# A change to a kernel

A Trainium2 kernel in raw Bass. Each change is traced through the code before it is run; then its result is given, and at the end why.

## The inputs

From the reference program:

~~~python
kernel_name = 'mk_macaron_d1_jaxref_r4_95fe4b'
~~~

The reference program's inputs, by name, type and shape:

~~~text
L0_attn_x: float32 [8, 1024, 256]
L0_attn_ln_g: float32 [256]
L0_attn_ln_b: float32 [256]
L0_attn_Wq: float32 [256, 256]
L0_attn_bq: float32 [256]
L0_attn_Wk: float32 [256, 256]
L0_attn_bk: float32 [256]
L0_attn_Wv: float32 [256, 256]
L0_attn_bv: float32 [256]
L0_attn_Wp: float32 [256, 256]
L0_attn_Wo: float32 [256, 256]
L0_attn_bo: float32 [256]
L0_attn_u_bias: float32 [16, 16]
L0_attn_v_bias: float32 [16, 16]
L0_ffn_weight: float32 [256, 256]
L0_ffn_aux_weight1: float32 [256, 256]
L0_ffn_aux_weight2: float32 [256, 256]
L0_ffn_bias: float32 [256]
~~~

## The kernel

This version passes the check below. Parts that the changes do not touch are left out, as marked.

~~~python
from contextlib import ExitStack
import concourse.bass as bass
from concourse import mybir
F32 = mybir.dt.float32
ALU = mybir.AluOpType
ACT = mybir.ActivationFunctionType
P = 128
B, S, D, H = 8, 1024, 256, 16
DH = D // H
C = D // P
EPS = 1e-5
SCALE = DH ** -0.5
STRIP = 32
GAPS = 4
HALF = S // 2
TILES = S // P
UNITS = H * B
NT = UNITS * TILES
BODY = 2 * TILES
LEAD = 8
READ_LAG = 4
RING = 8
PITCH = S + 1
QUAD = 4
VW = 32
GROUP = 4
ROWS = GROUP * P
GROUPS = B * S // ROWS
HEAD_RING, X1_RING, X2_RING = 3, 4, 5
X_RING = 5
BIAS_LOADS, VECTOR_LOADS = 4, 14
QK_STORES = 5 * C
def at_once(eng, sem, value):
    eng.wait_ge(sem, value)
    eng.nop(nofuse=True)
def broadcast_groups(row, n=GROUP):
    return row.unsqueeze(1).to_broadcast([P, n, D])
def row_stats(eng, src, stats):
    for t in range(GROUP):
        ins = eng.bn_stats(stats[:, t, :], src[:, t, :])
    return ins
def row_moments(eng, stats, moments):
    for t in range(GROUP):
        ins = eng.bn_aggr(moments[:, t, :], stats[:, t, :])
    return ins
def normal_rows(eng, src, moments, scale, out):
    for t in range(GROUP):
        ins = eng.tensor_scalar(out[:, t, :], src[:, t, :], moments[:, t, 0:1], scale[:, t:t + 1],
                                ALU.subtract, ALU.mult)
    return ins
def turn_rows(eng, bank0, src, ident):
    for c in range(C):
        for t in range(GROUP):
            ins = eng.transpose(bank0[:, c, t * P:(t + 1) * P], src(t, c), ident[:, :])
    return ins
def rows_times(eng, banks, xT, w):
    for t in range(GROUP):
        for c in range(C):
            ins = eng.matmul(banks[:, t // 2, (t % 2) * D:(t % 2 + 1) * D],
                             xT[:, c, t * P:(t + 1) * P], w[:, c, :], start=(c == 0), stop=(c == C - 1))
    return ins
def front_phase(nc, keep, a):
    with ExitStack() as ctx:
        def sb(name, shape, dt=F32):
            return ctx.enter_context(nc.sbuf_tensor("fr_" + name, shape, dt))
        def ring(n, name, shape, dt=F32):
            return [sb(f"{name}{k}", shape, dt) for k in range(n)]
        def sem(name):
            return ctx.enter_context(nc.semaphore("fr_" + name))
        def sems(n, name):
            return [sem(f"{name}{k}") for k in range(n)]
        w_ffn, aux1, aux2 = (sb(n, [P, C, D]) for n in ("w_ffn", "aux1", "aux2"))
        wq_rows, wk_rows, wp_rows, w_pos = (sb(n, [P, C, D]) for n in ("wq_rows", "wk_rows", "wp_rows", "w_pos"))
        pe_T = sb("pe_T", [P, C, S])
        turned_w = sb("turned_w", [P, 2, C, D])
        aux12 = sb("aux12", [P, C, D])
        ln_b_rep = sb("ln_b_rep", [P, C, P])
        cols = sb("cols", [P, 6, C])
        bv_row = sb("bv_row", [P, D])
        bq_k = sb("bq_k", [P, 2, C])
        pos = sb("pos", [P, C, S])
        zeros = sb("zeros", [P, 2 * TILES])
        ffn_in, bias_in, vectors_in, pos_w_in, score_zero, pos_out, pos_keys_in = (
            sem(n) for n in ("ffn_in", "bias_in", "vectors_in", "pos_w_in", "score_zero", "pos_out", "pos_keys_in"))
        (qk_dealt, pos_dealt, pos_blank, w_turned, w_copied, aux_mm, aux_copied, w3_mm, w3_copied, zeroed, halved, ln_b_spread, bias_mm, bq_k_ready,
         qkv_scaled, pos_mm, pos_copied) = (
            sem(n) for n in ("qk_dealt", "pos_dealt", "pos_blank", "w_turned", "w_copied", "aux_mm", "aux_copied", "w3_mm", "w3_copied", "zeroed", "halved",
                             "ln_b_spread", "bias_mm", "bq_k_ready", "qkv_scaled", "pos_mm", "pos_copied"))
        LN_G, LN_B, BQ, BK, U, V = range(6)
        x = ring(X_RING, "x", [P, GROUP, D])
        x1, x1_bo, z1, z2, act_in = (ring(2, n, [P, GROUP, D]) for n in ("x1", "x1_bo", "z1", "z2", "act_in"))
        z1T, z2T = ring(2, "z1T", [P, C, ROWS]), ring(2, "z2T", [P, C, ROWS])
        (stats1, moments1, variance1, scale1), (stats2, moments2, variance2, scale2) = (
            (ring(2, f"stats{n}_", [P, GROUP, 6]), ring(2, f"moments{n}_", [P, GROUP, 2]),
             ring(2, f"variance{n}_", [P, GROUP]), ring(2, f"scale{n}_", [P, GROUP])) for n in (1, 2))
        qk = ring(2, "qk", [P, 3, C, ROWS])
        values = ring(2, "values", [P, H * P])
        ps_a, ps_b = (ctx.enter_context(nc.psum_tensor(f"fr_ps_{n}", [P, 2, 512], F32)) for n in ("a", "b"))
        ps_qk = ctx.enter_context(nc.psum_tensor("fr_ps_qk", [P, 4, 512], F32))
        x_in, x1_out, qk_out, v_out = sems(X_RING, "x_in"), sems(2, "x1_out"), sems(2, "qk_out"), sems(2, "v_out")
        stats1_ready, moments1_ready, variance1_ready, scale1_ready, z1_ready = (
            sem(n + "1_ready") for n in ("stats", "moments", "variance", "scale", "z"))
        stats2_ready, moments2_ready, variance2_ready, scale2_ready, z2_ready = (
            sem(n + "2_ready") for n in ("stats", "moments", "variance", "scale", "z"))
        (turned1, zT1, ffn, biased, tanhed, x1_ready, x1_bo_ready, turned2, zT2, qk_mm, q_copied, k_copied,
         v_mm, v_copied) = (
            sem(n) for n in ("turned1", "zT1", "ffn", "biased", "tanhed", "x1_ready", "x1_bo_ready", "turned2",
                             "zT2", "qk_mm", "q_copied", "k_copied", "v_mm", "v_copied"))
        rows = a["L0_attn_x"].rearrange("b (g t p) d -> p (b g) t d", p=P, t=GROUP)
        x1_rows = a["x1"].rearrange("(g t p) d -> p g t d", p=P, t=GROUP)
        value_rows = a["values"].rearrange("(b h) p n -> b p h n", b=B)
        block = ctx.enter_context(nc.Block())
        def real(g):
            return 0 <= g < GROUPS
        def chunks(w):
            return w.rearrange("(c p) n -> p c n", p=P)
        def by_feature(v):
            return v.rearrange("(c p) -> p c", p=P)
        def dealt(w):
            return w.rearrange("p (h c d) -> p c h d", c=C, d=DH // C)
        steps = range(-4, GROUPS + 1)
        @block.sync
        def _(sp):
            def load(g):
                sp.dma_start(x[g % X_RING][:, :, :], rows[:, g, :, :]).then_inc(x_in[g % X_RING], 16)
            load(0)
            for dst, src in ((w_ffn, "L0_ffn_weight"), (aux1, "L0_ffn_aux_weight1"), (aux2, "L0_ffn_aux_weight2")):
                sp.dma_start(dst[:, :, :], chunks(a[src])).then_inc(ffn_in, 16)
            load(1)
            sp.dma_start(wp_rows[:, :, :], chunks(a["L0_attn_Wp"])).then_inc(pos_w_in, 16)
            sp.dma_start(pe_T[:, :, :], chunks(a["pe_T"])).then_inc(pos_w_in, 16)
            load(2)
            load(3)
            load(4)
            sp.wait_ge(zeroed, 1)
            with nc.allow_non_contiguous_dma(reason="the zero column"):
                sp.dma_start(a["scores"].rearrange("n (t p c) -> p (n t) c", p=P, c=PITCH)[:, :, 0], zeros[:, :])\
                    .then_inc(score_zero, 16)
            for g in steps:
                if g == 0:
                    sp.wait_ge(pos_copied, 1)
                    for c in range(C):
                        sp.dma_start(a["pos_rows"][:, c * DH // C:(c + 1) * DH // C, :], pos[:, c, :])\
                            .then_inc(pos_out, 16)
                if g == 3:
                    sp.wait_ge(pos_out, 16 * C)
                    sp.wait_ge(pos_blank, 1)
                    for n in range(2):
                        first = (2 + n) * STRIP
                        sp.dma_start(keep["pos_keys"][first:first + STRIP:2, :].rearrange("d (h m) -> d h m", h=H),
                                     a["pos_rows"].rearrange("h d m -> d h m")[:, :, n * HALF:(n + 1) * HALF])\
                            .then_inc(pos_keys_in, 16)
# ... lines 153 to 157 left out
                if real(g - 1):
# ... lines 159 to 164 left out
                    sp.wait_ge(q_copied, g)
                    for o, slot in ((0, b * H + 1), (1, b * H)):
                        for c in range(C):
                            for strip in (2 * o, 2 * o + 1):
                                sp.dma_start(a["queries"][slot:slot + H, strip, c * half:(c + 1) * half,
                                                          k * ROWS:(k + 1) * ROWS], qk[k][:, o, c, :])\
                                    .then_inc(qk_out[k], 16)
# ... lines 172 to 184 left out
        def _(pe):
            def turn_weights():
                pe.wait_ge(ffn_in, 16 * 4)
                for k, w in enumerate((w_ffn, aux1)):
                    for c in range(C):
                        for r in range(C):
                            ins = pe.transpose(ps_qk[:, k, c * D + r * P:c * D + (r + 1) * P],
                                               w[:, r, c * P:(c + 1) * P], keep["ident"][:, :])
                ins.then_inc(w_turned, 1)
            def second_third():
                pe.wait_ge(w_copied, 1)
                for r in range(C):
                    for k in range(C):
                        ins = pe.matmul(ps_qk[:, 2, r * D:(r + 1) * D], turned_w[:, 1, k, r * P:(r + 1) * P],
                                        aux2[:, k, :], start=(k == 0), stop=(k == C - 1))
                ins.then_inc(aux_mm, 1)
            def biases():
                pe.wait_ge(ln_b_spread, 1)
                pe.wait_ge(qk_dealt, 1)
                for k in range(C):
                    pe.matmul(ps_b[:, 0, 0:D], ln_b_rep[:, k, :], keep["wv"][:, k, :], start=(k == 0),
                              stop=(k == C - 1))
                for i, w in enumerate(("wq", "wk")):
                    for c in range(C):
                        for k in range(C):
                            ins = pe.matmul(ps_b[:, 1, 2 * i + c:2 * i + c + 1], keep[w][:, k, c * P:(c + 1) * P],
                                            cols[:, LN_B, k:k + 1], start=(k == 0), stop=(k == C - 1))
                ins.then_inc(bias_mm, 1)
            def whole_ffn():
                pe.wait_ge(aux_copied, 1)
                for r in range(C):
                    for k in range(C):
                        ins = pe.matmul(ps_qk[:, 3, r * D:(r + 1) * D], turned_w[:, 0, k, r * P:(r + 1) * P],
                                        aux12[:, k, :], start=(k == 0), stop=(k == C - 1))
                ins.then_inc(w3_mm, 1)
            def positions():
                pe.wait_ge(pos_dealt, 1)
                pe.wait_ge(w3_copied, 1)
                for c in range(C):
                    for n in range(2):
                        for k in range(C):
                            ins = pe.matmul(ps_qk[:, 2 * c + n, :], w_pos[:, k, c * P:(c + 1) * P],
                                            pe_T[:, k, n * 512:(n + 1) * 512], start=(k == 0), stop=(k == C - 1))
                ins.then_inc(pos_mm, 1)
# ... lines 229 to 231 left out
            for g in steps:
# ... lines 233 to 236 left out
                if real(g + 3):
                    pe.wait_ge(z1_ready, g + 4)
                    if real(g - 2):
                        pe.wait_ge(v_copied, g - 1)
                    elif real(g + 2):
                        pe.wait_ge(zT1, g + 3)
                    turn_rows(pe, ps_a, lambda t, f: z1[(g + 3) % 2][:, t, f * P:(f + 1) * P], keep["ident"])\
                        .then_inc(turned1, 1)
                if real(g + 2):
                    pe.wait_ge(zT1, g + 3)
                    if real(g):
                        pe.wait_ge(zT2, g + 1)
                    elif real(g + 1):
                        pe.wait_ge(biased, g + 2)
                    rows_times(pe, ps_b, z1T[g % 2], keep["w3"]).then_inc(ffn, 1)
                if real(g - 1):
                    if real(g + 3):
                        pe.wait_ge(zT1, g + 4)
                    elif real(g - 2):
                        pe.wait_ge(v_copied, g - 1)
                    rows_times(pe, ps_a, z2T[(g - 1) % 2], keep["wv"]).then_inc(v_mm, 1)
                if g == -1:
                    positions()
                if real(g + 1):
                    pe.wait_ge(z2_ready, g + 2)
                    if real(g + 2):
                        pe.wait_ge(biased, g + 3)
                    else:
                        pe.wait_ge(zT2, g + 1)
                    turn_rows(pe, ps_b, lambda t, f: z2[(g + 1) % 2][:, t, f * P:(f + 1) * P], keep["ident"])\
                        .then_inc(turned2, 1)
                if real(g):
                    pe.wait_ge(zT2, g + 1)
                    if g == 0:
                        pe.wait_ge(pos_copied, 1)
                        pe.wait_ge(qkv_scaled, 1)
                    else:
                        pe.wait_ge(q_copied, g)
                        pe.wait_ge(k_copied, g)
# ... lines 276 to 282 left out
        def _(act):
            act.dma_start(keep["ident"][:, :], a["ident"]).then_inc(ffn_in, 16)
            with nc.allow_non_contiguous_dma(reason="vectors of 256 by feature"):
                act.dma_start(cols[:, LN_B, :], by_feature(a["L0_attn_ln_b"])).then_inc(bias_in, 16)
                for w, src in ((keep["wv"], "L0_attn_Wv"), (wq_rows, "L0_attn_Wq"), (wk_rows, "L0_attn_Wk")):
                    act.dma_start(w[:, :, :], chunks(a[src])).then_inc(bias_in, 16)
                act.dma_start(cols[:, LN_G, :], by_feature(a["L0_attn_ln_g"])).then_inc(vectors_in, 16)
                act.dma_start(bv_row[:, :], a["L0_attn_bv"].partition_broadcast(P)).then_inc(vectors_in, 16)
# ... lines 291 to 296 left out
            act.dma_start(keep["wo"][:, :, :], chunks(a["L0_attn_Wo"])).then_inc(vectors_in, 16)
            for dst, src in ((keep["b_ffn"], "L0_ffn_bias"), (keep["bo"], "L0_attn_bo")):
                act.dma_start(dst[:, :], a[src].partition_broadcast(P)).then_inc(vectors_in, 16)
            act.dma_start(keep["fold"][:, :], a["fold"]).then_inc(vectors_in, 16)
            act.wait_ge(w_turned, 1)
# ... lines 302 to 305 left out
            for g in steps:
# ... lines 307 to 320 left out
                if real(g - 1):
# ... lines 322 to 325 left out
                    for o in range(2):
                        for f in range(C):
                            ins = act.activation(
                                qk[k][:, o, f, :].rearrange("p (t u g) -> p t g u", u=P // GAPS, g=GAPS),
                                ps_qk[:, f, :].rearrange("p (t g u) -> p t g u", u=P // GAPS, g=GAPS),
                                ACT.Identity, bias=keep["b_qk"][:, o, f:f + 1])
                    ins.then_inc(q_copied, 1)
# ... lines 333 to 345 left out
        def _(dve):
            def copy_keys(g):
                k = g % 2
                dve.wait_ge(qk_mm, g + 1)
                if g > 1:
                    dve.wait_ge(qk_out[k], 16 * QK_STORES * (g // 2))
                for f in range(C):
                    ins = dve.tensor_scalar(qk[k][:, 2, f, :], ps_qk[:, 2 + f, :], keep["b_qk"][:, 2, f:f + 1], None,
                                            ALU.add)
                ins.then_inc(k_copied, 1)
            def statistics1(g):
                dve.wait_ge(x_in[g % X_RING], 16 * (g // X_RING + 1))
                row_stats(dve, x[g % X_RING], stats1[g % 2]).then_inc(stats1_ready, 1)
                at_once(dve, stats1_ready, g + 1)
                row_moments(dve, stats1[g % 2], moments1[g % 2]).then_inc(moments1_ready, 1)
                dve.wait_ge(moments1_ready, g + 1)
                dve.tensor_scalar(variance1[g % 2][:, :], moments1[g % 2][:, :, 1], EPS, None, ALU.add)\
                    .then_inc(variance1_ready, 1)
            def normalise1(g):
                dve.wait_ge(scale1_ready, g + 1)
                if real(g - 2):
                    dve.wait_ge(turned1, g - 1)
                normal_rows(dve, x[g % X_RING], moments1[g % 2], scale1[g % 2], z1[g % 2]).then_inc(z1_ready, 1)
            def add_bias(g):
                dve.wait_ge(ffn, g + 1)
                dve.tensor_tensor(act_in[g % 2][:, :, :], ps_b[:, :, :].rearrange("p a (t d) -> p (a t) d", d=D),
                                  broadcast_groups(keep["b_ffn"][:, :]), ALU.add).then_inc(biased, 1)
            def residual(g):
                dve.wait_ge(tanhed, g + 1)
                dve.scalar_tensor_tensor(x1[g % 2][:, :, :].rearrange("p t d -> p (t d)"),
                                         act_in[g % 2][:, :, :].rearrange("p t d -> p (t d)"), 0.5,
                                         x[g % X_RING][:, :, :].rearrange("p t d -> p (t d)"), ALU.mult, ALU.add)\
                    .then_inc(x1_ready, 1)
            def copy_values(g):
                b, k = g // 2, g % 2
                dve.wait_ge(v_mm, g + 1)
                if b > 1:
                    dve.wait_ge(v_out[b % 2], 16 * (b // 2))
                dst = values[b % 2][:, :].rearrange("p (h t d) -> p t h d", h=H, d=DH)
                dve.tensor_tensor(dst[:, k * GROUP:(k + 1) * GROUP, :, :],
                                  ps_a[:, :, :].rearrange("p a (t h d) -> p (a t) h d", h=H, d=DH),
                                  broadcast_groups(keep["bv"][:, :]).rearrange("p t (h d) -> p t h d", d=DH),
                                  ALU.add).then_inc(v_copied, 1)
            def statistics2(g):
                dve.wait_ge(x1_ready, g + 1)
                row_stats(dve, x1[g % 2], stats2[g % 2]).then_inc(stats2_ready, 1)
                at_once(dve, stats2_ready, g + 1)
                row_moments(dve, stats2[g % 2], moments2[g % 2]).then_inc(moments2_ready, 1)
                dve.wait_ge(moments2_ready, g + 1)
                dve.tensor_scalar(variance2[g % 2][:, :], moments2[g % 2][:, :, 1], 1.0 + EPS, EPS * EPS, ALU.mult,
                                  ALU.add).then_inc(variance2_ready, 1)
            def add_bo(g):
                if g > 1:
                    dve.wait_ge(x1_out[g % 2], 16 * (g // 2))
                dve.tensor_tensor(x1_bo[g % 2][:, :, :], x1[g % 2][:, :, :], broadcast_groups(keep["bo"][:, :]),
                                  ALU.add).then_inc(x1_bo_ready, 1)
            def normalise2(g):
                dve.wait_ge(scale2_ready, g + 1)
                if real(g - 2):
                    dve.wait_ge(turned2, g - 1)
                normal_rows(dve, x1[g % 2], moments2[g % 2], scale2[g % 2], z2[g % 2]).then_inc(z2_ready, 1)
            def spread_ln_b():
                dve.wait_ge(bias_in, 16 * BIAS_LOADS)
                for c in range(C):
                    ins = dve.tensor_copy(ln_b_rep[:, c, :], cols[:, LN_B, c:c + 1].to_broadcast([P, P]))
                ins.then_inc(ln_b_spread, 1)
                for w, src in (("wq", wq_rows), ("wk", wk_rows)):
                    for kk in range(C):
                        ins = dve.tensor_copy(keep[w][:, kk, :].rearrange("p (c h d) -> p c h d", c=C, h=H),
                                              dealt(src[:, kk, :]))
                ins.then_inc(qk_dealt, 1)
            def biases():
                dve.wait_ge(bias_mm, 1)
                dve.wait_ge(vectors_in, 16 * VECTOR_LOADS)
                dve.tensor_tensor(keep["bv"][:, :], ps_b[:, 0, 0:D], bv_row[:, :], ALU.add)
                dve.tensor_tensor(bq_k[:, :, :].rearrange("p i c -> p (i c)"), ps_b[:, 1, 0:4],
                                  cols[:, BQ:BK + 1, :].rearrange("p i c -> p (i c)"), ALU.add).then_inc(bq_k_ready, 1)
                dve.wait_ge(bq_k_ready, 1)
                dve.tensor_tensor(keep["b_qk"][:, 0, :], bq_k[:, 0, :], cols[:, U, :], ALU.add)
                dve.tensor_tensor(keep["b_qk"][:, 1, :], bq_k[:, 0, :], cols[:, V, :], ALU.add)
                dve.tensor_copy(keep["b_qk"][:, 2, :], bq_k[:, 1, :])
                for w in ("wq", "wk", "wv"):
                    for c in range(C):
                        ins = dve.tensor_scalar(keep[w][:, c, :], keep[w][:, c, :], cols[:, LN_G, c:c + 1], None,
                                                ALU.mult)
                ins.then_inc(qkv_scaled, 1)
            dve.memset(keep["minus_half"][:, :], -0.5).then_inc(halved, 1)
            dve.memset(zeros[:, :], 0.0).then_inc(zeroed, 1)
            for g in steps:
                if g == -3:
                    spread_ln_b()
                if g == -2:
                    biases()
                if real(g - 1):
                    copy_keys(g - 1)
                if real(g + 4):
                    statistics1(g + 4)
                if real(g + 2):
                    add_bias(g + 2)
                if real(g + 4):
                    normalise1(g + 4)
                if real(g + 2):
                    residual(g + 2)
                if real(g - 1):
                    copy_values(g - 1)
                if real(g + 2):
                    statistics2(g + 2)
                    add_bo(g + 2)
                    normalise2(g + 2)
        @block.gpsimd
        def _(pool):
            pool.memset(keep["pos_keys"][P // 2:P, :], 0.0).then_inc(pos_blank, 1)
            pool.wait_ge(halved, 1)
            pool.wait_ge(pos_blank, 1)
            for g in steps:
                if real(g + 4):
                    pool.wait_ge(variance1_ready, g + 5)
                    pool.tensor_tensor(scale1[g % 2][:, :], variance1[g % 2][:, :], keep["minus_half"][:, :], ALU.pow)\
                        .then_inc(scale1_ready, 1)
                if real(g + 2):
                    pool.wait_ge(variance2_ready, g + 3)
                    pool.tensor_tensor(scale2[g % 2][:, :], variance2[g % 2][:, :], keep["minus_half"][:, :], ALU.pow)\
                        .then_inc(scale2_ready, 1)
def attention_phase(nc, keep, a):
    with ExitStack() as ctx:
        def sb(name, shape, dt=F32):
            return ctx.enter_context(nc.sbuf_tensor("at_" + name, shape, dt))
        def psum(name, shape):
            return ctx.enter_context(nc.psum_tensor("at_" + name, shape, F32))
        def sem(name):
            return ctx.enter_context(nc.semaphore("at_" + name))
        def sems(name, n):
            return [sem(f"{name}{k}") for k in range(n)]
        pos_out = sb("pos_out", [P, RING, S])
        pos_in = sb("pos_in", [P, RING, S])
        neg_max = sb("neg_max", [P, RING])
        prob = [sb(f"prob{k}", [P, TILES, QUAD * P]) for k in range(2)]
        left = [sb(f"left{k}", [P, S]) for k in range(2)]
        right = [sb(f"right{k}", [P, HALF]) for k in range(2)]
        v_in = [sb(f"v_in{k}", [P, P]) for k in range(2)]
        v_aug = [sb(f"v_aug{k}", [P, TILES, VW]) for k in range(2)]
        head_T = sb("head_T", [P, P])
        inverse = sb("inverse", [P, QUAD])
        head = [sb(f"head{k}", [P, TILES * DH]) for k in range(2)]
        ps_pos, ps_con, ps_turn = (psum(n, [P, 2, 512]) for n in ("ps_pos", "ps_con", "ps_turn"))
        ps_pv, ps_head = psum("ps_pv", [P, P]), psum("ps_head", [P, QUAD, VW])
        written, read = sems("written", RING), sems("read", RING)
        q_in, k_in, vals_in, head_out = (sems(n, 2) for n in ("q_in", "k_in", "vals_in", "head_out"))
        first_in, p_ready = sem("first_in"), sem("p_ready")
        (pos_mm, pos_copied, con_mm, scored, shifted, turned, exped, pv_mm, pv_copied, head_mm, inverted,
         normed, v_ready, cleared, blanked) = (
            sem(n) for n in ("pos_mm", "pos_copied", "con_mm", "scored", "shifted", "turned", "exped",
                             "pv_mm", "pv_copied", "head_mm", "inverted", "normed", "v_ready", "cleared", "blanked"))
        class Tile:
            def __init__(self, r, t):
                self.r, self.t = r, t
                self.unit_in_body, self.i = t // TILES, t % TILES
                self.slot, self.side = t % RING, self.unit_in_body % 2
            def count(self, each=1, add=0):
                return self.r * (BODY * each) + (self.t * each + add)
            def rounds(self, n, add=0):
                return self.r * (16 * BODY // n) + 16 * (self.t // n + add)
            def units(self, each=1, add=0):
                return self.r * (2 * each) + (self.unit_in_body * each + add)
            def quads(self, add=0):
                return self.r * (BODY // QUAD) + (self.t // QUAD + add)
            def real(self):
                return not isinstance(self.r, int) or 0 <= self.r * BODY + self.t < NT
            def last_unit(self):
                return isinstance(self.r, int) and self.r * 2 + self.unit_in_body == UNITS - 1
            def past(self, n):
                return not isinstance(self.r, int) or self.r * BODY + self.t - n >= 0
            def unit(self):
                return self.r * 2 + self.unit_in_body
        def rounds(eng, step):
            last = NT // BODY - 1
            for t in range(BODY):
                step(0, t)
            with eng.Fori(1, last) as r:
                for t in range(BODY):
                    step(r, t)
            for t in range(BODY + 12):
                step(last, t)
        score_dram = a["scores"]
        block = ctx.enter_context(nc.Block())
        @block.sync
        def _(sp):
            def load_queries(u):
                if u.past(BODY):
                    at_once(sp, con_mm, u.units(TILES, -TILES))
                at_once(sp, pos_mm, u.units(TILES))
                rows = 2 * STRIP if u.last_unit() else P
                sp.dma_start(left[u.side][0:rows:2, :],
                             a["queries"][u.unit() + 1].rearrange("s d m -> (s d) m")[0:rows // 2, :])\
                    .then_inc(q_in[u.side], 16)
            def load_keys(u):
                if u.past(BODY):
                    at_once(sp, con_mm, u.units(TILES, -TILES))
                sp.dma_start(right[u.side][0:2 * STRIP:2, :], a["keys"][u.unit()].rearrange("n d m -> (n d) m"))\
                    .then_inc(k_in[u.side], 16)
            def load_values(u):
                if u.past(BODY):
                    at_once(sp, v_ready, u.units(1, -1))
                sp.dma_start(v_in[u.side][:, :], a["values"][u.unit(), :, :]).then_inc(vals_in[u.side], 16)
            def write(w):
                at_once(sp, pos_copied, w.count(1, 1))
                dst = score_dram[w.side, w.i * P * PITCH:(w.i + 1) * P * PITCH]
                sp.dma_start(dst.rearrange("(g u c) -> u g c", g=GAPS, c=PITCH)[:, :, 1:], pos_out[:, w.slot, :])\
                    .then_inc(written[w.slot], 16)
            def read_back(t):
                if t.i == 0:
                    at_once(sp, written[t.slot], t.rounds(RING, 1))
                if t.i + 1 < TILES:
                    n = Tile(t.r, t.t + 1)
                    at_once(sp, written[n.slot], n.rounds(RING, 1))
                if t.past(RING):
                    at_once(sp, turned, t.count(2, 2 - 2 * RING))
                src = score_dram[t.side, (t.i * P + 1) * S:(t.i * P + 1 + P) * S]
                sp.dma_start(pos_in[:, t.slot, :], src.rearrange("(g u c) -> u g c", g=GAPS, c=S))\
                    .then_inc(read[t.slot], 16)
            def store_head(t):
                at_once(sp, normed, t.units(2, 2))
                sp.dma_start(a["heads"][t.unit(), :, :].rearrange("(g u) n -> u g n", g=GAPS), head[t.side][:, :])\
                    .then_inc(head_out[t.side], 16)
            def step(r, t):
                w = Tile(r, t + LEAD)
                if w.real():
                    write(w)
                back = Tile(r, t + LEAD - READ_LAG)
                if back.real():
                    read_back(back)
                for at, load in ((0, load_queries), (1, load_keys), (2, load_values)):
                    if t % TILES == at and Tile(r, t - at + TILES).real():
                        load(Tile(r, t - at + TILES))
                done = Tile(r, t - TILES)
                if t % TILES == 7 and done.real():
                    store_head(done)
            sp.wait_ge(blanked, 1)
            sp.dma_start(left[1][2 * STRIP:P:2, :], a["queries"][0].rearrange("s d m -> (s d) m")[STRIP:2 * STRIP, :])\
                .then_inc(first_in, 16)
            load_queries(Tile(0, 0))
            load_keys(Tile(0, 0))
            load_values(Tile(0, 0))
            for w in range(LEAD):
                write(Tile(0, w))
                if w >= READ_LAG:
                    read_back(Tile(0, w - READ_LAG))
            rounds(sp, step)
            for k in range(2):
                sp.wait_ge(head_out[k], 16 * UNITS // 2)
        @block.tensor
        def _(pe):
            def strips(t, side, first, banks, signal):
                for n in range(2):
                    rows = slice(first + STRIP * n, first + STRIP * (n + 1))
                    ins = pe.matmul(banks[:, n, :], left[side][rows, t.i * P:(t.i + 1) * P],
                                    right[side][rows, :], start=True, stop=True)
                ins.then_inc(signal, 1)
            def content_room(t):
                if t.i == 0:
                    pe.wait_ge(q_in[t.side], t.r * 16 + 16)
                    pe.wait_ge(k_in[t.side], t.r * 16 + 16)
                if t.past(1):
                    pe.wait_ge(scored, t.count())
            def positional_room(t):
                if t.i == 0:
                    pe.wait_ge(p_ready, t.units(1, 1))
                if t.past(1):
                    pe.wait_ge(pos_copied, t.count())
            def turn(t):
                pe.wait_ge(shifted, t.count(1, 1))
                for n in range(2):
                    if t.past(1):
                        pe.wait_ge(exped, t.count(2, n - 1))
                    for j in range(4):
                        kt = 4 * n + j
                        ins = pe.transpose(ps_turn[:, n, j * P:(j + 1) * P],
                                           pos_in[:, t.slot, kt * P:(kt + 1) * P], keep["ident"][:, :])
                    ins.then_inc(turned, 1)
            def times_values(t, part):
                if part == 0:
                    pe.wait_ge(v_ready, t.units(1, 1))
                    pe.wait_ge(exped, t.count(2, 2 * QUAD))
                    if t.past(QUAD):
                        pe.wait_ge(pv_copied, t.quads())
                for kt in range(TILES // QUAD * part, TILES // QUAD * (part + 1)):
                    for g in range(QUAD):
                        ins = pe.matmul(ps_pv[VW * g:VW * (g + 1), :], v_aug[t.side][:, kt, :],
                                        prob[t.t // QUAD % 2][:, kt, g * P:(g + 1) * P],
                                        start=(kt == 0), stop=(kt == TILES - 1))
                if part == QUAD - 1:
                    ins.then_inc(pv_mm, 1)
            def turn_heads(t):
                pe.wait_ge(pv_copied, t.quads(1))
                if t.past(QUAD):
                    pe.wait_ge(normed, t.quads())
                pe.transpose(ps_head[:, :, :].rearrange("p g v -> p (g v)"), head_T[:, :], keep["ident"][:, :])\
                    .then_inc(head_mm, 1)
            def step(r, t):
                if Tile(r, t).real():
                    content_room(Tile(r, t))
                if Tile(r, t + LEAD).real():
                    positional_room(Tile(r, t + LEAD))
                if Tile(r, t).real():
                    strips(Tile(r, t), Tile(r, t).side, 0, ps_con, con_mm)
                if Tile(r, t + LEAD).real():
                    strips(Tile(r, t + LEAD), Tile(r, t).side, 2 * STRIP, ps_pos, pos_mm)
                part = (t - 6) % QUAD
                if Tile(r, t - 6 - part).real():
                    times_values(Tile(r, t - 6 - part), part)
                if part == 0 and Tile(r, t - 10).real():
                    turn_heads(Tile(r, t - 10))
                if Tile(r, t - 2).real():
                    turn(Tile(r, t - 2))
            pe.wait_ge(cleared, 1)
            pe.wait_ge(first_in, 16)
            for t in range(LEAD):
                positional_room(Tile(0, t))
                strips(Tile(0, t), 1, 2 * STRIP, ps_pos, pos_mm)
            rounds(pe, step)
        @block.scalar
        def _(act):
            def copy_positional(t):
                act.wait_ge(pos_mm, t.count(1, 1))
                if t.past(RING):
                    act.wait_ge(written[t.slot], t.rounds(RING))
                act.activation(pos_out[:, t.slot, :], ps_pos[:, :, :].rearrange("p a m -> p (a m)"), ACT.Copy)\
                    .then_inc(pos_copied, 1)
            def exponentials(t):
                if t.i % QUAD == 0 and t.past(2 * QUAD):
                    act.wait_ge(pv_mm, t.quads(-1))
                for n in range(2):
                    act.wait_ge(turned, t.count(2, n + 1))
                    k = t.t % QUAD
                    act.activation(prob[t.t // QUAD % 2][:, 4 * n:4 * n + 4, k * P:(k + 1) * P],
                                   ps_turn[:, n, :].rearrange("p (j i) -> p j i", i=P), ACT.Exp)\
                        .then_inc(exped, 1)
            def step(r, t):
                if Tile(r, t + LEAD).real():
                    copy_positional(Tile(r, t + LEAD))
                if Tile(r, t - 2).real():
                    exponentials(Tile(r, t - 2))
            for t in range(LEAD):
                copy_positional(Tile(0, t))
            rounds(act, step)
        @block.vector
        def _(dve):
            def total(t):
                dve.wait_ge(con_mm, t.count(1, 1))
                dve.wait_ge(read[t.slot], t.rounds(RING, 1))
                if t.past(RING):
                    dve.wait_ge(shifted, t.count(1, 1 - RING))
                dve.nop(nofuse=True)
                dve.tensor_tensor_reduce(pos_in[:, t.slot, :], ps_con[:, :, :].rearrange("p a m -> p (a m)"),
                                         pos_in[:, t.slot, :], -SCALE, 3.0e38, ALU.add, ALU.min,
                                         neg_max[:, t.slot:t.slot + 1]).then_inc(scored, 1)
            def copy_products(t):
                dve.wait_ge(pv_mm, t.quads(1))
                if t.past(QUAD):
                    dve.wait_ge(head_mm, t.quads())
                dve.tensor_copy(head_T[:, :], ps_pv[:, :]).then_inc(pv_copied, 1)
            def normalise(t):
                dve.wait_ge(head_mm, t.quads(1))
                if t.past(QUAD):
                    dve.wait_ge(normed, t.quads())
                dve.reciprocal(inverse[:, :], ps_head[:, :, DH]).then_inc(inverted, 1)
                dve.wait_ge(inverted, t.quads(1))
                if t.i == 0 and t.past(BODY):
                    dve.wait_ge(head_out[t.side], t.r * 16 + 16 * (t.unit_in_body // 2))
                q = t.i // QUAD
                dve.tensor_tensor(head[t.side][:, :].rearrange("p (t d) -> p t d", d=DH)[:, QUAD * q:QUAD * (q + 1), :],
                                  ps_head[:, :, 0:DH], inverse[:, :].unsqueeze(2).to_broadcast([P, QUAD, DH]),
                                  ALU.mult).then_inc(normed, 1)
            def step(r, t):
                if t % QUAD == 2 and Tile(r, t - 10).real():
                    copy_products(Tile(r, t - 10))
                if t % QUAD == 3 and Tile(r, t - 11).real():
                    normalise(Tile(r, t - 11))
                if Tile(r, t).real():
                    total(Tile(r, t))
            rounds(dve, step)
        @block.gpsimd
        def _(pool):
            def less_maximum(t):
                at_once(pool, scored, t.count(1, 1))
                pool.tensor_scalar(pos_in[:, t.slot, :], pos_in[:, t.slot, :], -1.0, neg_max[:, t.slot:t.slot + 1],
                                   ALU.mult, ALU.add).then_inc(shifted, 1)
            def copy_values(t):
                pool.wait_ge(vals_in[t.side], t.r * 16 + 16 * (t.unit_in_body // 2 + 1))
                if t.past(BODY):
                    pool.wait_ge(pv_mm, t.units(2, -2))
                pool.nop(nofuse=True)
                pool.tensor_copy(v_aug[t.side][:, :, 0:DH], v_in[t.side][:, :].rearrange("p (j d) -> p j d", d=DH))\
                    .then_inc(v_ready, 1)
            def copy_pos_keys(u):
                if u.past(BODY):
                    pool.wait_ge(pos_mm, u.units(TILES, -TILES))
                    pool.wait_ge(shifted, u.count(1, 3 - 2 * TILES))
                    pool.nop(nofuse=True)
                pool.tensor_copy(right[1 - u.side][P // 2:P, :],
                                 keep["pos_keys"][P // 2:P, bass.ds(u.unit() % H * HALF, HALF)]).then_inc(p_ready, 1)
                at_once(pool, p_ready, u.units(1, 1))
            def step(r, t):
                if Tile(r, t).real():
                    less_maximum(Tile(r, t))
                    if t % TILES == 2 and Tile(r, t - 2 + 2 * TILES).real():
                        copy_pos_keys(Tile(r, t - 2 + 2 * TILES))
                    if t % TILES == 0:
                        copy_values(Tile(r, t))
# ... lines 755 to 766 left out
def closing_phase(nc, keep, a):
    with ExitStack() as ctx:
        def ring(n, name, shape, dt=F32):
            return [ctx.enter_context(nc.sbuf_tensor(f"cl_{name}{k}", shape, dt)) for k in range(n)]
        def sem(name):
            return ctx.enter_context(nc.semaphore("cl_" + name))
        def sems(n, name):
            return [sem(f"{name}{k}") for k in range(n)]
# ... lines 775 to 780 left out
        ps_head, ps_proj, ps_z, ps_ffn = (ctx.enter_context(nc.psum_tensor("cl_ps_" + n, [P, 2, 512], F32))
# ... lines 782 to 792 left out
        def real(g):
            return 0 <= g < GROUPS
# ... lines 795 to 797 left out
            def load_heads(b):
                sp.dma_start(heads[b % HEAD_RING][:, :, :], head_rows[b]).then_inc(heads_in[b % HEAD_RING], 16)
            def load_x1(g):
                sp.dma_start(x1_bo[g % X1_RING][:, :, :], x1_rows[:, g, :, :]).then_inc(x1_in[g % X1_RING], 16)
# ... lines 802 to 868 left out
        def _(dve):
            def add_bias(g):
                dve.wait_ge(ffn, g + 1)
                if real(g - 2):
                    dve.wait_ge(out_ready, g - 1)
                dve.tensor_tensor(act_in[g % 2][:, :, :], ps_ffn[:, :, :].rearrange("p a (t d) -> p (a t) d", d=D),
                                  broadcast_groups(keep["b_ffn"][:, :]), ALU.add).then_inc(biased, 1)
            def normalise(g):
                dve.wait_ge(scale_ready, g + 1)
                if real(g - 2):
                    dve.wait_ge(turned2, g - 1)
                normal_rows(dve, x2[g % X2_RING], moments[g % 2], scale[g % 2], z[g % 2]).then_inc(z_ready, 1)
            def residual_out(g):
                dve.wait_ge(tanhed, g + 1)
                if real(g - 2):
                    dve.wait_ge(out_done[g % 2], 16 * (g // 2))
                dve.scalar_tensor_tensor(out[g % 2][:, :, :].rearrange("p t d -> p (t d)"),
                                         act_in[g % 2][:, :, :].rearrange("p t d -> p (t d)"), 0.5,
                                         x2[g % X2_RING][:, :, :].rearrange("p t d -> p (t d)"), ALU.mult, ALU.add)\
                    .then_inc(out_ready, 1)
            def residual(g):
                dve.wait_ge(proj, g + 1)
                dve.wait_ge(x1_in[g % X1_RING], 16 * (g // X1_RING + 1))
                if real(g - X2_RING):
                    dve.wait_ge(out_ready, g - X2_RING + 1)
                dve.tensor_tensor(x2[g % X2_RING][:, :, :], ps_proj[:, :, :].rearrange("p a (t d) -> p (a t) d", d=D),
                                  x1_bo[g % X1_RING][:, :, :], ALU.add).then_inc(x2_ready, 1)
            def statistics(g):
                dve.wait_ge(x2_ready, g + 1)
                row_stats(dve, x2[g % X2_RING], stats[g % 2]).then_inc(stats_ready, 1)
                at_once(dve, stats_ready, g + 1)
                row_moments(dve, stats[g % 2], moments[g % 2]).then_inc(moments_ready, 1)
                dve.wait_ge(moments_ready, g + 1)
                dve.tensor_scalar(variance[g % 2][:, :], moments[g % 2][:, :, 1], EPS, None, ALU.add)\
                    .then_inc(variance_ready, 1)
            for g in steps:
# ... lines 905 to 914 left out
        def _(pool):
            for g in range(GROUPS):
                pool.wait_ge(variance_ready, g + 1)
                pool.tensor_tensor(scale[g % 2][:, :], variance[g % 2][:, :], keep["minus_half"][:, :], ALU.pow)\
                    .then_inc(scale_ready, 1)
def macaron_layer(nc, a):
    def scratch(name, shape, dt=F32):
        a[name] = nc.dram_tensor("scratch_" + name, shape, dt, kind="Internal").ap()
    scratch("scores", [2, S * PITCH])
    scratch("pos_rows", [H, DH, S])
    scratch("queries", [UNITS + 1, 4, DH, S])
# ... lines 926 to 929 left out
    with ExitStack() as ctx:
        def sb(name, shape, dt=F32):
            return ctx.enter_context(nc.sbuf_tensor("keep_" + name, shape, dt))
# ... lines 933 to 942 left out
_INS = ['L0_attn_x', 'L0_attn_ln_g', 'L0_attn_ln_b', 'L0_attn_Wq', 'L0_attn_bq', 'L0_attn_Wk', 'L0_attn_bk',
        'L0_attn_Wv', 'L0_attn_bv', 'L0_attn_Wp', 'L0_attn_Wo', 'L0_attn_bo', 'L0_attn_u_bias', 'L0_attn_v_bias',
        'L0_ffn_weight', 'L0_ffn_aux_weight1', 'L0_ffn_aux_weight2', 'L0_ffn_bias']
def constants():
    import math
    import numpy as np
    pos = np.arange(S, dtype=np.float32)[:, None]
    div = np.exp(np.arange(0, D, 2, dtype=np.float32) * np.float32(-math.log(10000.0) / D))
    ang = pos * div
    pe = np.stack([np.sin(ang), np.cos(ang)], axis=-1).reshape(S, D)
    return {"pe_T": np.ascontiguousarray(pe.T, dtype=np.float32), "ident": np.eye(P, dtype=np.float32),
            "fold": np.tile(np.eye(VW, dtype=np.float32), (P // VW, 1))}
def kernel(**inputs):
# ... lines 956 to 962 left out
    for name, x in given.items():
        arrays[f"in_{name}_dram"] = x
        args[name] = nc.dram_tensor(f"in_{name}_dram", x.shape, _mybir.dt.from_np(x.dtype), kind="ExternalInput").ap()
    args["out"] = nc.dram_tensor("out_0_dram", [B, S, D], F32, kind="ExternalOutput").ap()
# ... lines 967 to 970 left out
~~~

## The check

Each version is built for the chip and then run in the instruction-level simulator with its race detector on. The run must end, and the outputs must be finite and agree with the reference within bounds. A version can fail by a data race, a semaphore race, a deadlock, NaN or inf, wrong values, a read of memory that it has not written, or a refusal by the build. The simulator fills memory that was never written with NaN and refuses most reads of bytes that still belong to an earlier tile.

## Change 1, to the kernel above

~~~diff
--- before.py
+++ after.py
@@ -19,6 +19,7 @@
 BODY = 2 * TILES
 LEAD = 8
 READ_LAG = 4
+PARTS = 2
 RING = 8
 PITCH = S + 1
 QUAD = 4
@@ -504,7 +505,7 @@
             def count(self, each=1, add=0):
                 return self.r * (BODY * each) + (self.t * each + add)
             def rounds(self, n, add=0):
-                return self.r * (16 * BODY // n) + 16 * (self.t // n + add)
+                return self.r * (16 * PARTS * BODY // n) + 16 * PARTS * (self.t // n + add)
             def units(self, each=1, add=0):
                 return self.r * (2 * each) + (self.unit_in_body * each + add)
             def quads(self, add=0):
@@ -547,33 +548,44 @@
                 if u.past(BODY):
                     at_once(sp, v_ready, u.units(1, -1))
                 sp.dma_start(v_in[u.side][:, :], a["values"][u.unit(), :, :]).then_inc(vals_in[u.side], 16)
-            def write(w):
+            def part(rows, n):
+                return rows[:, n:GAPS:PARTS]
+            def may_write(w):
                 at_once(sp, pos_copied, w.count(1, 1))
+            def write(w, n):
                 dst = score_dram[w.side, w.i * P * PITCH:(w.i + 1) * P * PITCH]
-                sp.dma_start(dst.rearrange("(g u c) -> u g c", g=GAPS, c=PITCH)[:, :, 1:], pos_out[:, w.slot, :])\
+                sp.dma_start(part(dst.rearrange("(g u c) -> u g c", g=GAPS, c=PITCH)[:, :, 1:], n),
+                             pos_out[n:P:PARTS, w.slot, :])\
                     .then_inc(written[w.slot], 16)
-            def read_back(t):
+            def may_read(t):
                 if t.i == 0:
                     at_once(sp, written[t.slot], t.rounds(RING, 1))
                 if t.i + 1 < TILES:
                     n = Tile(t.r, t.t + 1)
                     at_once(sp, written[n.slot], n.rounds(RING, 1))
-                if t.past(RING):
-                    at_once(sp, turned, t.count(2, 2 - 2 * RING))
+            def read_back(t, n):
                 src = score_dram[t.side, (t.i * P + 1) * S:(t.i * P + 1 + P) * S]
-                sp.dma_start(pos_in[:, t.slot, :], src.rearrange("(g u c) -> u g c", g=GAPS, c=S))\
+                sp.dma_start(pos_in[n:P:PARTS, t.slot, :],
+                             part(src.rearrange("(g u c) -> u g c", g=GAPS, c=S), n))\
                     .then_inc(read[t.slot], 16)
+            def write_and_read(w, back):
+                if w.real():
+                    may_write(w)
+                elif back.real():
+                    at_once(sp, turned, back.count(2, 2 - 2 * RING))
+                if back.real():
+                    may_read(back)
+                for n in range(PARTS):
+                    if w.real():
+                        write(w, n)
+                    if back.real():
+                        read_back(back, n)
             def store_head(t):
                 at_once(sp, normed, t.units(2, 2))
                 sp.dma_start(a["heads"][t.unit(), :, :].rearrange("(g u) n -> u g n", g=GAPS), head[t.side][:, :])\
                     .then_inc(head_out[t.side], 16)
             def step(r, t):
-                w = Tile(r, t + LEAD)
-                if w.real():
-                    write(w)
-                back = Tile(r, t + LEAD - READ_LAG)
-                if back.real():
-                    read_back(back)
+                write_and_read(Tile(r, t + LEAD), Tile(r, t + LEAD - READ_LAG))
                 for at, load in ((0, load_queries), (1, load_keys), (2, load_values)):
                     if t % TILES == at and Tile(r, t - at + TILES).real():
                         load(Tile(r, t - at + TILES))
@@ -587,9 +599,7 @@
             load_keys(Tile(0, 0))
             load_values(Tile(0, 0))
             for w in range(LEAD):
-                write(Tile(0, w))
-                if w >= READ_LAG:
-                    read_back(Tile(0, w - READ_LAG))
+                write_and_read(Tile(0, w), Tile(0, w - READ_LAG))
             rounds(sp, step)
             for k in range(2):
                 sp.wait_ge(head_out[k], 16 * UNITS // 2)
~~~

### Trace

1. The hunks in order.
   - Constants: adds `PARTS = 2`.
   - `Tile.rounds`: the DMA count per tile goes from 16 to `16 * PARTS` = 32. Its printed users are waits on `written[...]` and `read[...]`.
   - Sync block: `write` and `read_back` are split into halves over `pos_out[n:P:PARTS, ...]` and `pos_in[n:P:PARTS, ...]`, with the DRAM side cut by `part`. The waits move into `may_write` and `may_read`.
   - The `turned` wait leaves `read_back`. It stays in `write_and_read` only on the branch where `w` is not real.
   - `step` and the prologue call `write_and_read`.

2. Do the halves pair the right rows? `dst.rearrange("(g u c) -> u g c", g=GAPS, c=PITCH)[:, :, 1:]` has shape [32, 4, 1024], and `part` takes g = n, n+2, giving [32, 2, 1024].
   - The old pairing put (u, g) on partition 4u+g. `pos_out[n:P:2]` lists partitions n, n+2, n+4, n+6, …, that is u=0 g=n, u=0 g=n+2, u=1 g=n, and so on.
   - The order matches. For n=1, partitions 1..127 in steps of 2 give 64, and g=1,3 give 2. Both sides hold 65536 elements.
   - The read side uses the same cut with `c=S`. Each half fills one parity of partitions, and together they cover all 128.

3. Are the operands legal? Stepped partition slices on DMAs are already used in `left[u.side][0:rows:2, :]`. A [32, g, 1024] DRAM view against a flat partition list is what the old DMA had. The innermost run is 1024 fp32 in both. The new slices have an odd start and an end that the step does not hit exactly. Ordinary slice arithmetic gives 64 and 2; the builder's arithmetic is not printed, so a little doubt stays.

4. Counts. Each slot serves `BODY // RING` = 2 tiles per body.
   - `16 * PARTS * BODY // n` = 16·2·16//8 = 64 = 2·32. For t=0, `rounds(RING, 1)` is 32; for t=8 it is 64; for r=1, t=0 it is 96.
   - Each write issues two DMAs of 16, and so does each read. The last tile, r=63 t=15, waits 63·64+64 = 4096, which is 128 tiles per slot × 32. The counts agree.
   - `head_out`, `vals_in`, `q_in` and `k_in` spell out their 16s and do not use `rounds`.

5. Can a partial count satisfy a wait? The Trainium skill's DMA page warns that two DMAs in flight sharing a semaphore can fill each other's counts, so while both are in flight only a total that needs both increments is safe.
   - `written[slot]`: waits are for multiples of 32. The next pair for that slot needs `pos_copied` of tile w+8, and `copy_positional` first waits `written[t.slot]` for `rounds(RING)`, the full total through w. No increment of the next pair can stand in.
   - `read[slot]`: DVE waits 32k. The next pair into the slot must come after `total` of the old tile; this depends on step 6.

6. Who now protects `pos_in[slot]` from being overwritten while PE still transposes it? The removed wait was `turned >= 2*back + 2 - 16`, the end of tile back-8. At sync step t, w = t+8 and back = t+4, so tile t-4 must be turned.
   - `may_write` waits `pos_copied >= t+9`. ACT does `copy_positional(t+8)` in its step t, after step t-1 issued `exponentials(t-3)`. That one has `act.wait_ge(turned, t.count(2, n + 1))`, for n=1 the value 2(t-3)+2, larger than the required 2(t-4)+2.
   - The PSUM page of the skill says ScalarE's queue is strict FIFO, so the copy cannot run before that wait passes. `pos_copied` reaching t+9 therefore implies tile t-4 and also t-3 are turned.
   - First trip that matters: t=4, w=12, back=8, tile 0 needs turned 2. ACT has passed turned >= 4 in `exponentials(1)`. Middle, r=1 t=0: w global 24, back 20, tile 12 needs 26; ACT has passed 28 for tile 13. Steps t=0..3 of round 0 have back 4..7, first uses of the slots.
   - Chain behind `turned`: PE waits `shifted`, Pool waits `scored`, DVE waits `read`. So the earlier users of the slot and the old read pair are all ordered before it. Both the overwrite and the `read` question close.

7. The tail: r=63, t=8..11 has w = t+8 ≥ 16, so w is not real, and back = 12..15. The `elif` waits `turned` for back-8 directly, as before. At t ≥ 12 neither is real and nothing is issued.

8. Prologue: w=0..3 gives `Tile(0, -4..-1)`, for which `real()` is false, so only writes happen. w=4..7 reads tiles 0..3 with no earlier slot user.

9. Does waiting for `written` before issuing `write(w)` make a cycle? `may_read(back)` needs tiles back (only at `i == 0`) and back+1 = w-3. Both were issued in earlier calls: at w=4, tiles 0 and 1. For i=7 only its own rows are needed, and tile 7 was awaited one step earlier as the successor of tile 6. DMA completion depends on nothing later, so no cycle.

10. DRAM overlap between `write(w, n)` and `read_back(back, n)` in flight together. Tile i reads flat [131072i+1024, 131072i+132096), inside written tiles i and i+1 of 131200 each; for i=7 the end is 1049600 = 8·131200.
   - w is i+4 on the same side for i<4, or i-4 on the other side. Disjoint.
   - Each read half needs all gaps of tiles i and i+1, and `may_read` waits for 32, both halves.
   - Overwriting unit U-2: the tile at w-16 and the one before it were read before their `scored`, which lies under the `turned` chain of step 6. The old write lies under ACT's `written` waits. Ordered.
   - The two halves touch different rows and different partitions; column 0 is still skipped.

11. Did the dropped `turned` wait cover other sync work? `load_queries` waits `con_mm` and `pos_mm`, `load_keys` waits `con_mm`, `load_values` waits `v_ready`, and `store_head` waits `normed`. Each carries its own wait. `part` in the tensor block is a separate local name. The unprinted Pool lines 755 to 766 are not judged.

12. Weighing: no fault found. The riskiest access is the read into `pos_in` without its direct `turned` wait. It is closed by `act.wait_ge(turned, t.count(2, n + 1))` ahead of `copy_positional` in ACT's FIFO, seen through `at_once(sp, pos_copied, w.count(1, 1))`. The remaining doubt is the builder's handling of the odd-start stepped slices. The forecast is a pass.

Verdict before the run: it passes the check (chance of passing: 88 in 100).

### Result

The version passed the check. It also gave the right result on a Trainium2 chip.

## Why change 1 passed

A near version deadlocked:

~~~text
DeadlockException: Deadlock detected!
simulate(): machine quiescent with 5 timeline(s) still parked — deadlock:
  The program has branches, so an instruction said to be still to come may never run.
  Core 0: SP is stuck at I-2920 (EventSemaphore): at_turned (Sem190) is 2048 and must be >= 2050. Everything found on this core that adds to it has run; PE I-4325 (Matmult, kernel.py:632) is the last in program order.
[cut]
~~~

From that version to this one:

~~~diff
--- before.py
+++ after.py
@@ -572,5 +572,5 @@
                 if w.real():
                     may_write(w)
-                else:
+                elif back.real():
                     at_once(sp, turned, back.count(2, 2 - 2 * RING))
                 if back.real():
~~~

The easiest place to break is the tail of `for t in range(BODY + 12)`. A write normally carries the `turned` protection: `may_write` waits `pos_copied`, and ACT passes `act.wait_ge(turned, t.count(2, n + 1))` in an earlier step of its FIFO queue. When `w` is no longer real, a direct wait must replace it, but only while a read still needs the slot. `elif back.real():` says exactly that.

NT = 16·8·8 = 1024 tiles, and `turn` adds 2 each, so `turned` ends at 2048. In the last round (r = 63), `back` has global number 1012+t and the wait is `2*(1012+t) - 14`. For t = 8..11, backs 1020..1023 need 2026..2032, which are reachable.

The near version's bare `else` also waits at t = 12..27, where nothing is read. At t = 19 the value is exactly 2048. At t = 20 it is 2050, which is the message: `at_turned` is 2048 and must be >= 2050, with everything that adds to it already run. SP then never reaches t = 23, where `store_head` stores the last unit. The rule comes from the code's own counts and the message: a wait must not exceed the total of all increments.

The trace in hindsight. The forecast was right. Step 6 decided the data order: the dropped `turned` wait is implied through `pos_copied` and ACT's queue. Recounted, back 8 needs 2 and ACT has passed 4; back 20 needs 26 and ACT has passed 28. Step 7 covers the branch at issue, with backs 12..15 served by `elif` and no wait from t = 12, though it did not compute the 2048 limit that makes the condition necessary. Steps 4, 5, 9 and 10 recount correctly, 4096 and 1049600 included.

One sentence of step 10 overstates: a read half does not need all gaps of tiles i and i+1. For i = 0 the half n = 0 reads flat [1024, 33792) and [66560, 99328), all inside tile 0. Those ranges cross into gaps written by both halves, so the wait for 32 is still right and covers more than is needed; the conclusion stands.

The doubt in step 3 about odd-start stepped slices is settled by the pass and by the right result on the chip. Pool lines 755 to 766 were left unjudged, as step 11 said.

To carry over. When a wait is moved out of a guarded block in a software-pipelined loop, check the drain trips: the wait needs the guard of the access it protects, and its value there must not exceed the semaphore's final total.
